# A change to a kernel

A Trainium2 kernel in raw Bass. Each change is traced through the code before it is run; then its result is given, and at the end why.

## The inputs

The reference program's inputs, by name, type and shape:

~~~text
x: float32 [16, 256, 128]
ctx_768: float32 [16, 64, 96]
mask_1x1xSxS2_bk0: bool [1, 1, 256, 64]
g_xattn: float32 [4]
g_ffn: float32 [4]
L0_xattn_Wq: float32 [128, 512]
L0_xattn_Wk: float32 [96, 512]
L0_xattn_Wv: float32 [96, 512]
L0_xattn_Wo: float32 [512, 128]
L0_xattn_bo: float32 [128]
L0_ffn_gate_w: float32 [8, 128]
L0_ffn_down_w: float32 [8, 64, 128]
L0_ffn_down_b: float32 [8, 64]
L0_ffn_up_w: float32 [8, 128, 64]
L0_ffn_up_b: float32 [8, 128]
L1_xattn_wq: float32 [128, 128]
L1_xattn_bq: float32 [128]
L1_xattn_wk: float32 [96, 128]
L1_xattn_bk: float32 [128]
L1_xattn_wv: float32 [96, 128]
L1_xattn_bv: float32 [128]
L1_xattn_wo: float32 [128, 128]
L1_xattn_bo: float32 [128]
L1_ffn_router_w: float32 [128, 8]
L1_ffn_router_b: float32 [8]
L1_ffn_we_gate: float32 [8, 128, 128]
L1_ffn_we_up: float32 [8, 128, 128]
L1_ffn_we_down: float32 [8, 128, 128]
L2_xattn_Wq: float32 [128, 1024]
L2_xattn_Wk: float32 [96, 1024]
L2_xattn_Wv: float32 [96, 1024]
L2_xattn_Wo: float32 [1024, 128]
L2_xattn_bo: float32 [128]
L2_ffn_gate_w: float32 [8, 128]
L2_ffn_gate_bias: float32 [8]
L2_ffn_w1: float32 [8, 128, 128]
L2_ffn_w3: float32 [8, 128, 128]
L2_ffn_w2: float32 [8, 128, 128]
L2_ffn_sw1: float32 [256, 128]
L2_ffn_sw3: float32 [256, 128]
L2_ffn_sw2: float32 [128, 256]
L3_xattn_ln_gamma: float32 [128]
L3_xattn_ln_beta: float32 [128]
L3_xattn_Wq: float32 [128, 1024]
L3_xattn_Wkv: float32 [96, 2048]
L3_xattn_Wo: float32 [1024, 128]
L3_xattn_bo: float32 [128]
L3_ffn_clip_x: float32 [1]
L3_ffn_clip_down: float32 [1]
L3_ffn_w_gate: float32 [352, 128]
L3_ffn_w_up: float32 [352, 128]
L3_ffn_w_down: float32 [128, 352]
~~~

## The kernel

This version passes the check below. Parts that the changes do not touch are left out, as marked.

~~~python
from collections import namedtuple
from contextlib import ExitStack
import concourse.bass as bass
from concourse import mybir
F32 = mybir.dt.float32
BF16 = mybir.dt.bfloat16
F32R = mybir.dt.float32r
U8 = mybir.dt.uint8
I32 = mybir.dt.int32
ALU = mybir.AluOpType
ACT = mybir.ActivationFunctionType
AX = mybir.AxisListType
ds = bass.ds
P = 128
BATCHES = 16
SEQ = 256
D = 128
KEYS = 64
DC = 96
TILES = BATCHES * SEQ // P
BANK = 512
# ... lines 22 to 24 left out
BN = 64
# ... lines 26 to 32 left out
        self.l, self.H, self.dh, self.K, self.scale = l, H, dh, K, dh ** -0.5
        self.C = H // 2
        self.halves = H * KEYS // BANK
        self.tile0 = TILES * l
        self.half0 = TILES * sum(b.halves for b in before)
        self.fill0 = BATCHES * sum(b.halves for b in before)
        self.small = dh < KEYS
        self.gfill0 = BATCHES * sum(b.halves for b in before if not b.small)
        self.mn0 = sum(b.H // 8 for b in before)
        self.md0 = sum(b.H // 8 for b in before if not b.small)
ATTN = []
# ... lines 44 to 53 left out
RG = 8
SLOT = 2 * P
# ... lines 56 to 62 stand in the diff
POS_OPS = 5
PICKED = {1: 8, 2: 2}
# ... lines 65 to 93 left out
class Signals:
    def __init__(self, sem):
        self.x_loaded = sem("x_loaded")
        self.small_loaded = sem("small_loaded")
# ... lines 98 to 100 left out
        self.attn_w_loaded = sem("attn_w_loaded")
# ... lines 102 to 112 left out
        self.mn_done = sem("mn_done")
# ... lines 114 to 120 stand in the diff
        self.q1_evac = sem("q1_evac")
# ... lines 122 to 125 left out
        self.add_row_made = sem("add_row_made")
# ... lines 127 to 132 left out
        self.xT_evac = sem("xT_evac")
        self.scores_done = sem("scores_done")
        self.max_done = sem("max_done")
        self.sub_done = sem("sub_done")
# ... lines 137 to 141 left out
        self.turned_evac = sem("turned_evac")
        self.out_done = sem("out_done")
        self.x_done = sem("x_done")
# ... lines 145 to 148 left out
        self.xT2_evac = sem("xT2_evac")
        self.ctx_b_done = sem("ctx_b_done")
        self.g_done = sem("g_done")
        self.g_evac = sem("g_evac")
        self.v_done = sem("v_done")
        self.v_evac = sem("v_evac")
# ... lines 155 to 170 left out
        self.router_evac = sem("router_evac")
# ... lines 172 to 175 left out
        self.rank_evac = sem("rank_evac")
# ... lines 177 to 244 left out
def is_tile(n):
    return not isinstance(n, int) or 0 <= n < TILES
def ranked(l, t):
    k, u = (t - 12) // RG, (t - 12) % RG
    return k if u == RANK_PHASE[l] and 0 <= k < 3 else None
def is_pair(n):
    return not isinstance(n, int) or 0 <= n < BATCHES // 2
def is_batch(b):
    return not isinstance(b, int) or 0 <= b < BATCHES
def done(eng, sem, n):
    if not isinstance(n, int) or n >= 0:
        eng.wait_ge(sem, n + 1)
# ... lines 257 to 262 left out
def flamingo_program(nc, io):
    with ExitStack() as ctx:
        def sb(name, shape, dt=F32):
            return ctx.enter_context(nc.sbuf_tensor(name, shape, dt))
        def ps(name, shape, dt=F32):
            return ctx.enter_context(nc.psum_tensor(name, shape, dt))
        def sem(name):
            return ctx.enter_context(nc.semaphore(name))
        S = [ps("S0", [P, 1024]), ps("S1", [P, 1024])]
        PT = ps("PT", [P, 1024])
        GV = ps("GV", [P, BANK])
        OX = ps("OX", [P, BANK])
# ... lines 275 to 281 stand in the diff
        ctxT = sb("ctxT", [P, BATCHES * KEYS])
        arena = sb("arena", [P, 12288])
        probs = arena[:, 0:4096].rearrange("p (n c) -> p n c", n=4)
        G = arena[:, 4096:8192].rearrange("p (n c) -> p n c", n=4)
        V = arena[:, 8192:10240].rearrange("p (n c) -> p n c", n=2)
# ... lines 287 to 290 left out
        wo_in = sb("wo_in", [P, 1024])
        hid3 = arena[:, :].rearrange("p (c t) -> p c t", c=3)
        M = sb("M", [P, 16, D])
        N = sb("N", [P, 16, D])
        ctx_b = sb("ctx_b", [P, 2, KEYS])
        ident = sb("ident", [P, P])
        ident_bf = sb("ident_bf", [P, P], BF16)
        ones = sb("ones", [P, P])
# ... lines 299 to 301 left out
        tg = sb("tg", [P, 8])
        bo_in = sb("bo_in", [P, 4, D])
        add_row = sb("add_row", [P, D])
        ln_g = sb("ln_g", [P, 1])
        ln_b = sb("ln_b", [P, 1])
        bq_in = sb("bq_in", [P, 1])
# ... lines 308 to 317 stand in the diff
        mask_f = sb("mask_f", [P, 2, KEYS])
# ... lines 319 to 324 left out
        xT = sb("xT", [P, 2, P])
        stats2 = sb("stats2", [P, 4, 6])
        xn2 = sb("xn2", [P, 2, D])
        nmax = sb("nmax", [P, 2, 16])
        zsum = sb("zsum", [P, 2, 16])
        zinv = sb("zinv", [P, 2, 16])
        pT = sb("pT", [P, 2, 1024])
        wd_all = sb("wd_all", [P, EXPERTS * BN])
        qT = wd_all[:, 0:2 * P].rearrange("p (a t) -> p a t", a=2)
# ... lines 334 to 431 left out
        def _(sp):
            def load(dst, src, sm):
                sp.dma_start(dst, src).then_inc(sm, 16)
# ... lines 435 to 442 stand in the diff
                    sp.dma_start(wq_in[:, 0:w], io["L1_xattn_wq"]).then_inc(s.attn_w_loaded, 16)
                    sp.dma_start(wk_in[0:DC, 0:w], io["L1_xattn_wk"]).then_inc(s.attn_w_loaded, 16)
                else:
# ... lines 446 to 456 stand in the diff
            load(gates_in[:, 4:8], io["g_ffn"].partition_broadcast(P), s.gates_loaded)
            load(clip_in[:, 0:1], io["L3_ffn_clip_x"].partition_broadcast(P), s.gates_loaded)
            load(clip_in[:, 1:2], io["L3_ffn_clip_down"].partition_broadcast(P), s.gates_loaded)
            load(bo_in[:, 0, :], io["L0_xattn_bo"].partition_broadcast(P), s.gates_loaded)
            for q in range(4):
                load(x[:, 8 * q:8 * q + 8, :], x_tok[:, 8 * q:8 * q + 8, :], s.x_loaded if q else s.x0_loaded)
            for l in range(1, 4):
                load(bo_in[:, l, :], io[f"L{l}_xattn_bo"].partition_broadcast(P), s.small_loaded)
# ... lines 465 to 471 stand in the diff
            load(mask_in[:, :, :], io["mask_1x1xSxS2_bk0"].rearrange("a b (h p) k -> p (a b h) k", p=P), s.small_loaded)
            sp.wait_ge(s.consts2, 4)
            load(wd_all[:, :], io["L0_down_T"], s.f0_loaded)
# ... lines 475 to 484 left out
            zeros = q_in[:, :, :, :].rearrange("p a c d -> p (a c d)")
# ... lines 486 to 507 left out
            def slots(l):
# ... lines 509 to 514 left out
                for j in range(SLOTS):
                    J = SLOTS * (l - 1) + j
                    sp.wait_ge(s.slot_y, J + 1)
                    sp.dma_start(sorted_rows(y_sorted, store_at, j), ys[:, J % Y_RING, :, :]).then_inc(s.y_stored[J % Y_RING], 16)
# ... lines 519 to 523 left out
            for g in range(GROUPS):
                n = 4 * group_at(3, g)
                sp.wait_ge(s.y_done, g + 1)
# ... lines 527 to 533 stand in the diff
            pool.memset(ones[:, :], 1.0).then_inc(s.consts_made, 1)
# ... lines 535 to 538 left out
            pool.memset(hmask[:, :], 1.0).then_inc(s.consts_made, 1)
# ... lines 540 to 594 left out
            def attention(a):
                def deviations(t, r):
# ... lines 597 to 608 left out
                    else:
# ... lines 610 to 613 left out
                        pool.wait_ge(s.rstd_step, NORM_STEPS * 3 + min(t + 5, TILES) + max(t, 0))
                    pool.tensor_tensor(inverse[:, r, kinds, 1], inverse[:, r, kinds, 0], neg_half[:, :].to_broadcast(wide), ALU.pow).then_inc(s.rstd_done, 1)
                def step(t, r, i, between=None):
                    T = a.tile0 + t
                    b = 2 * i + (r + 3) // 2
                    if r % 2 == 1 and is_batch(b):
# ... lines 620 to 630 stand in the diff
                            last_rows_stored(a.l - 1)
# ... lines 632 to 651 left out
                    if chunks and 0 <= t + 2 < chunks:
                        n = t + 2
                        cols = slice(256 * n, 256 * n + 256)
# ... lines 655 to 710 left out
            pool.tensor_copy(wq1, wq_in[:, 0:P]).then_inc(s.wq1_copied, 1)
            pool.wait_ge(s.out_done, TILES)
# ... lines 713 to 715 left out
            for b in range(0, BATCHES, 2):
                pool.load(picked, picks0[0:1, b:b + 2, :].rearrange("p b k -> p (b k)"))
                for n in range(4):
                    e = pool.snap(picked[n], min_val=0, max_val=EXPERTS - 1)
                    ins = pool.tensor_copy(wd_sel[:, b + n // 2, BN * (n % 2):BN * (n % 2) + BN], wd_all[:, ds(e * BN, BN)])
# ... lines 721 to 727 stand in the diff
            for v in range(8):
# ... lines 729 to 762 left out
        def _(act):
# ... lines 764 to 766 left out
            def gates():
                act.wait_ge(s.gates_loaded, GATES)
                act.activation(tg[:, :], gates_in[:, :], ACT.Tanh).then_inc(s.tg_made, 1)
                act.activation(sig[:, :], clip_in[:, :], ACT.Exp, scale=-1.0).then_inc(s.sig_exp, 1)
                act.wait_ge(s.tg_made, 1)
            def prep(a, between=None):
                K = a.K
                if between:
                    between()
# ... lines 776 to 782 stand in the diff
                        ins.then_inc(sm, 1)
# ... lines 784 to 797 stand in the diff
                    return
# ... lines 799 to 810 left out
            def attention(a):
                routed, rt0 = a.l in (1, 2), TILES * (a.l - 1)
                def step(t, r, i, between=None):
# ... lines 814 to 821 stand in the diff
                        pr = probs[:, (r + 1) % 4, 0:a.H * KEYS]
# ... lines 823 to 848 left out
                    def filled(k):
                        if r % 2 == 1:
# ... lines 851 to 855 left out
                            if a.l in (2, 3) and pair == 1 and kk == 0:
                                for J in range(SLOTS * (a.l - 1) - Y_RING, SLOTS * (a.l - 1)):
                                    act.wait_ge(s.y_stored[J % Y_RING], 16 * (J // Y_RING + 1))
                            dst = G[:, ds(2 * (pair % 2), 2), 256 * kk:256 * kk + 256]
                            act.activation(dst.rearrange("p b (h k) -> p h b k", h=4), GV[:, :].rearrange("p (h b k) -> p h b k", h=4, b=2),
                                           ACT.Copy).then_inc(s.g_evac, 1)
                            return
# ... lines 863 to 888 stand in the diff
            prep(ATTN[0], gates)
# ... lines 890 to 902 left out
            def gelu(b):
                done(act, s.up0_done, b)
                done(act, s.down0_done, b - 4)
                act.activation(h0[:, b % 4, :], S[b // 2 % 2][:, BANK * (b % 2):BANK * (b % 2) + SEQ], ACT.Gelu,
                               bias=w0col[:, 1, b:b + 1]).then_inc(s.act0_done, 1)
# ... lines 908 to 912 left out
                    gelu(b)
# ... lines 914 to 920 stand in the diff
                                         ACT.Copy if out is M else ACT.Identity, scale=scale)
                ins.then_inc(sm, 1)
            def moe(l, step):
                def one(d):
                    done(act, s.gu_done, d.k)
                    done(act, s.hid_done, d.k - 2)
                    act.activation(silu[:, d.k % 2, :], S[0][:, BANK * (d.k % 2):BANK * (d.k % 2) + BANK], ACT.Silu).then_inc(s.silu_done, 1)
# ... lines 928 to 969 left out
            def gate3(g):
                act.activation(xnT[:, ds(g * BANK, BANK)], xnT[:, ds(g * BANK, BANK)], ACT.Identity,
                               scale=sx[:, 1:2], bias=magic[:, :]).then_inc(s.x_scaled, 1)
            def integers_x(g):
# ... lines 974 to 977 left out
                act.activation(xq[:, ds(g, 1), :].rearrange("p a t -> p (a t)"), xnT[:, ds(g * BANK, BANK)], ACT.Identity,
                               bias=neg_magic[:, :]).then_inc(s.xq_made, 1)
# ... lines 980 to 1004 left out
            def integers_h(g):
# ... lines 1006 to 1008 left out
                act.activation(hq[:, g % 2, :, :], hid3[:, :, g * BANK:(g + 1) * BANK], ACT.Identity, bias=neg_magic[:, :]).then_inc(s.hq_made, 1)
# ... lines 1010 to 1015 left out
        @block.vector
# ... lines 1017 to 1033 stand in the diff
                routed = a.l in (1, 2)
                def normalised(n, slot):
                    return token_rows[a.l][:, n, 0:D] if routed and n < SPARSE else xn2[:, slot, :]
                def tokens(n):
                    return x[:, ds(tile(a.l, n), 1), :].rearrange("p a d -> p (a d)")
                def step(t, r, i, between=None):
                    def second_norm():
                        if is_tile(t - 2):
                            T, q = a.tile0 + t - 2, (r + 3) % 4
# ... lines 1043 to 1046 left out
                    def first_norm():
                        n = t + 4
                        if is_tile(n):
                            T = a.tile0 + n
                            dve.wait_ge(s.rstd_done, NORM_STEPS * a.l + t + 5)
# ... lines 1052 to 1061 stand in the diff
                            dve.tensor_tensor(xt, OX[:, 2 * P:3 * P], xt, ALU.add).then_inc(s.x_done, 1)
                    if is_tile(t + 4):
# ... lines 1064 to 1066 left out
                    if is_tile(t - 1):
                        dve.wait_ge(s.x_done, a.tile0 + t)
# ... lines 1069 to 1074 left out
                    if is_tile(t - 1):
                        dve.bn_stats(stats2[:, (r + 3) % 4, :], xt).then_inc(s.stats2_done, 1)
                    if is_tile(t + 4):
                        dve.wait_ge(s.stats_done, a.tile0 + t + 5)
                    if is_tile(t - 1):
                        dve.wait_ge(s.stats2_done, a.tile0 + t)
                    n = t + 2
# ... lines 1082 to 1089 stand in the diff
                        dve.bn_aggr(moments[:, r, 1, :], stats2[:, (r + 3) % 4, :]).then_inc(s.mv2_done, 1)
                    if is_tile(n):
                        dve.wait_ge(s.max_done, T + 1)
                        done(dve, s.turned, a.half0 + a.halves * (n - 4) + a.halves - 1)
                        dve.tensor_tensor(probs[:, j, 0:W].rearrange("p (h k) -> p h k", h=H), sc,
                                          nmax[:, p, 0:H].unsqueeze(2).to_broadcast([P, H, KEYS]), ALU.add).then_inc(s.sub_done, 1)
# ... lines 1096 to 1098 left out
                    if is_tile(n):
                        T, p, j = a.tile0 + n, (r + 1) % 2, (r + 1) % 4
# ... lines 1101 to 1413 left out
            def up_weights(b):
                if b % 2 == 0:
                    dve.load(picked, picks0[0:1, b:b + 2, :].rearrange("p b k -> p (b k)"))
                for k in range(2):
                    rows = slice(BN * k, BN * k + BN)
# ... lines 1419 to 1421 left out
            def add0(b):
                done(dve, s.down0_done, b)
                xb = x[:, 2 * b:2 * b + 2, :].rearrange("p t d -> p (t d)")
# ... lines 1425 to 1431 stand in the diff
                    if b + 3 < BATCHES:
# ... lines 1433 to 1439 left out
            dve.wait_ge(s.x0_done, BATCHES)
# ... lines 1441 to 1677 left out
        def _(pe):
            def mm(out, lhsT, rhs, start=True, stop=True):
                return pe.matmul(out, lhsT, rhs, start=start, stop=stop)
# ... lines 1681 to 1692 left out
            def prep(a):
                K = a.K
                pe.wait_ge(s.attn_w_loaded, W_LOADS[a.l])
                if a.l == 0:
                    pe.wait_ge(s.ctxT_evac, 2)
                for q in range(a.H // 8):
                    heads = [(h, slice(P * (h // 2 % 4), P * (h // 2 % 4) + P), slice(64 * (h % 2), 64 * (h % 2) + 64))
                             for h in range(8 * q, 8 * q + 8)]
                    for h, cols, rows in heads:
                        c = h // 2
                        ins = mm(m_banks[q][h % 2][0:K, cols], wk_in[rows, c * K:c * K + K], wq_in[rows, c * P:c * P + P])
                    ins.then_inc(s.m_done, 1)
                    for h, cols, rows in heads:
                        c = h // 2
                        ins = mm(n_banks[q][h % 2][0:K, cols], wv_in[rows, c * K:c * K + K], wo_in[rows, c * P:c * P + P])
                    ins.then_inc(s.mn_done, 1)
                if a.l == 0:
                    keep_busy(WARM_MN, S[0])
                pe.wait_ge(s.m_evac, a.mn0 + a.H // 8)
                pe.wait_ge(s.n_evac, a.mn0 + a.H // 8)
            def fold(a, n):
                q, K = n // 2, a.K
# ... lines 1715 to 1722 left out
                for h in range(8 * q, 8 * q + 8):
                    c, rows = h // 2, slice(64 * (h % 2), 64 * (h % 2) + 64)
# ... lines 1725 to 1728 left out
            def rank(l, k):
# ... lines 1730 to 1737 left out
                mm(out, ones[0:1, :], base_row[:, :, :], start=False).then_inc(s.rank_done, 1)
            def keys1():
                K = DC + 1
# ... lines 1741 to 1755 stand in the diff
                def step(t, r, i, between=None):
                    n = t + 2
                    if is_tile(n):
                        T, p = a.tile0 + n, r % 2
                        gb = 2 * i + (r + 2) // 2
                        pe.wait_ge(s.xT_evac, T + 1)
                        done(pe, s.sub_done, T - 2)
                        if a.small:
                            pe.wait_ge(s.q1_evac, n + 1)
                            pe.wait_ge(s.kbd_made, gb + 1)
                        else:
                            pair = i + (r + 2) // 4
                            pe.wait_ge(s.g_evac, a.gfill0 + 2 * a.halves * pair + 2 * a.halves)
                            gs = ds(2 * (pair % 2) + ((r + 2) // 2) % 2, 1)
                        for k in range(a.halves):
                            o = S[p][:, BANK * k:BANK * k + BANK]
                            cols = slice(BANK * k, BANK * k + BANK)
                            if a.small:
                                rows = slice(64 * k, 64 * k + 64)
                                ins = mm(o, qT[rows, p, :], G[rows, ((r + 2) // 2) % 2, 0:BANK])
                            else:
                                ins = mm(o, xT[:, p, :], G[:, gs, cols].rearrange("p a c -> p (a c)"), stop=a.l != 3)
                            if a.l == 3:
# ... lines 1779 to 1785 stand in the diff
                                done(pe, s.xT_evac, a.tile0 + min(t + 2, TILES - 1))
                                done(pe, s.xT2_evac, a.tile0 + max(min(t - 4, TILES - 1), -1))
                                if routed:
                                    done(pe, s.router_evac, rt0 + max(t - 5, -1))
                                if routed and ranked(a.l, t - 1) is not None:
                                    pe.wait_ge(s.rank_evac, 3 * (a.l - 1) + ranked(a.l, t - 1) + 1)
                        else:
                            pe.wait_ge(s.x_done, a.tile0 + t)
# ... lines 1794 to 1806 left out
                    if is_tile(t + 3):
                        pe.wait_ge(s.xn_done, a.tile0 + t + 4)
                        pe.transpose(OX[:, 0:P], xn[:, (r + 3) % 2, :], ident[:, :]).then_inc(s.xT_done, 1)
                    if is_tile(t - 3):
# ... lines 1811 to 1816 stand in the diff
                            if a.small or not is_pair(pair):
                                return
                            if k == 0:
                                done(pe, s.v_evac, a.fill0 + a.halves * (2 * i + (r + 3) // 2) - 1)
                                if isinstance(t, int) and t == FIRST + 2:
                                    done(pe, s.g_evac, a.gfill0 + kk - 1)
                                if a.l == 0:
                                    pe.wait_ge(s.ctxT_evac, 2)
                            else:
                                done(pe, s.g_evac, a.gfill0 + 2 * a.halves * pair + kk - 1)
                            for h in range(4):
                                ins = mm(GV[:, P * h:P * h + P], M[0:K, 4 * kk + h, :], ctxT[0:K, ds(group_at(a.l, pair) * P, P)])
                            ins.then_inc(s.g_done, 1)
                        else:
                            b = 2 * i + (r + 2) // 2
                            if not is_batch(b):
                                return
                            par = ((r + 2) // 2) % 2
# ... lines 1835 to 1853 stand in the diff
                        done(pe, s.turned_evac, a.half0 + a.halves * (t - 1) + k)
# ... lines 1855 to 1858 left out
                    def output():
                        vb = 2 * i + r // 2
                        pe.wait_ge(s.v_evac, a.fill0 + a.halves * vb + a.halves)
                        if is_tile(t + 3):
                            pe.wait_ge(s.xT_evac, a.tile0 + t + 4)
                        if is_tile(t - 3):
                            pe.wait_ge(s.xT2_evac, a.tile0 + t - 2)
                        if routed and is_tile(t - 4):
                            pe.wait_ge(s.router_evac, rt0 + t - 3)
                        if routed and ranked(a.l, t) is not None:
                            pe.wait_ge(s.rank_evac, 3 * (a.l - 1) + ranked(a.l, t) + 1)
                        for c in range(a.C):
                            if c % 4 == 0:
                                done(pe, s.turned_evac, a.half0 + a.halves * t + c // 4)
                            ins = mm(OX[:, 2 * P:3 * P], pT[:, r % 2, P * c:P * c + P], V[:, (r // 2) % 2, P * c:P * c + P],
                                     start=(c == 0), stop=(c == a.C - 1))
                        ins.then_inc(s.out_done, 1)
                    if isinstance(t, int) and t in DRAIN:
# ... lines 1877 to 1884 stand in the diff
                        turn(0)
                    if is_tile(t) and a.halves == 2:
# ... lines 1887 to 1905 stand in the diff
            step = attention(ATTN[0])
# ... lines 1907 to 1909 left out
            pe.wait_ge(s.xT2_evac, TILES)
            pe.wait_ge(s.f0_loaded, F0)
            pe.wait_ge(s.small_loaded, SMALL)
            pe.wait_ge(s.n_evac, ATTN[2].mn0)
# ... lines 1914 to 1926 left out
            for k in range(2):
                rows = slice(BN * k, BN * k + BN)
# ... lines 1929 to 1964 left out
            def moe(l, step):
                E = ffn_tiles[l]
# ... lines 1967 to 2071 left out
                for n, d in enumerate(last):
# ... lines 2073 to 2076 left out
                        beside(step, OPENING_EXPERT[l][d.e], next_gate_up)
# ... lines 2078 to 2094 stand in the diff
            for n in range(3):
                if n == 2:
# ... lines 2097 to 2100 left out
            mm(GV[:, 0:D], ones[:, :], row_d[:, :]).then_inc(s.q3_rs, 1)
# ... lines 2102 to 2124 left out
            down3(1, 1)
            with pe.Fori(1, 4) as i:
# ... lines 2127 to 2133 stand in the diff
ROUTE = {"pooled": 1, "exp0_ready": 3, "second0_ready": 8, "picked0": 10, "gates0": 20}
Q3 = {"inverses": 6, "weights": 10, "x_scale": 3, "h_scale": 3 + GROUPS + 2}
_INS = ["x", "ctx_768", "mask_1x1xSxS2_bk0", "g_xattn", "g_ffn",
# ... lines 2137 to 2143 stand in the diff
        "L3_xattn_ln_gamma", "L3_xattn_ln_beta", "L3_xattn_Wo", "L3_xattn_bo",
        "L3_ffn_clip_x", "L3_ffn_clip_down", "L3_ffn_w_gate", "L3_ffn_w_up", "L3_ffn_w_down"]
def kernel(**inputs):
# ... lines 2147 to 2149 left out
    nc = bacc.Bacc("TRN2", target_bir_lowering=False, num_devices=1)
# ... lines 2151 to 2162 stand in the diff
        wq = np.asarray(inputs[f"L{l}_xattn_Wq"])
        if l == 3:
            wk, wv = np.split(np.asarray(inputs["L3_xattn_Wkv"]), 2, axis=1)
# ... lines 2166 to 2173 left out
        laid_out[name] = inputs[name]
    for name in laid_out:
        a = np.ascontiguousarray(laid_out[name])
        arrays[f"in_{name}"] = a
        io[name] = nc.dram_tensor(f"in_{name}", a.shape, mybir.dt.from_np(a.dtype), kind="ExternalInput").ap()
    io["out"] = nc.dram_tensor("out", (BATCHES, SEQ, D), F32, kind="ExternalOutput").ap()
# ... lines 2180 to 2182 left out
~~~

## The check

Each version is built for the chip and then run in the instruction-level simulator with its race detector on. The run must end, and the outputs must be finite and agree with the reference within bounds. A version can fail by a data race, a semaphore race, a deadlock, NaN or inf, wrong values, a read of memory that it has not written, or a refusal by the build. The simulator fills memory that was never written with NaN and refuses most reads of bytes that still belong to an earlier tile.

## Change 1, to the kernel above

~~~diff
--- before.py
+++ after.py
@@ -56,7 +56,7 @@
 CAP = SPARSE * P + SLOT
 SLOTS = 2 * SPARSE * P // SLOT + EXPERTS - 1
 ROW = D + 1
-X_RING, Y_RING = 6, 4
+X_RING, Y_RING = 10, 4
 SCATTER_FROM = {1: 20, 2: 21}
 PICK_OPS, PICK0 = {1: 19, 2: 26}, {1: 20, 2: 96}
 LAST_PICK0 = {1: PICK0[1] + 3 * 19, 2: PICK0[2] + 3 * 26}
@@ -114,7 +114,8 @@
         self.m_done = sem("m_done")
         self.m_evac = sem("m_evac")
         self.n_evac = sem("n_evac")
-        self.kvm_made = sem("kvm_made")
+        self.attn_done = sem("attn_done")
+        self.attn_evac = sem("attn_evac")
         self.kT_done = sem("kT_done")
         self.wq1_copied = sem("wq1_copied")
         self.q1_done = sem("q1_done")
@@ -275,7 +276,6 @@
         halves = lambda t: (t[:, 0:BANK], t[:, BANK:2 * BANK])
         m_banks = [halves(PT), halves(S[0])]
         n_banks = [(GV[:, :], OX[:, :]), halves(S[1])]
-        n1_banks = [halves(S[1]), (GV[:, :], S[0][:, 0:BANK])]
         x = sb("x", [P, TILES, D])
         xnT_wide = sb("xnT", [P, SPARSE + TILES * P])
         xnT = xnT_wide[:, SPARSE:]
@@ -308,10 +308,11 @@
         hmask = sb("hmask", [P, 16])
         half_heads = sb("half_heads", [P, 8])
         bq_scaled = sb("bq_scaled", [P, 1])
-        wvT1 = sb("wvT1", [P, DC + 1])
         table = sb("table", [P, 1])
-        kvm_a = arena[:, 10368:10368 + 8 * (DC + 1)].rearrange("p (h k) -> p h k", h=8)
-        kvm_b = arena[:, 11392:11392 + 8 * (DC + 1)].rearrange("p (h k) -> p h k", h=8)
+        v_blocks_in = arena[0:DC + 1, 10368:10880]
+        v_blocks = N[0:DC + 1, 0:4, :].rearrange("p h d -> p (h d)").rearrange("p (e c) -> p e c", e=2)
+        wo1 = N[:, 4, :]
+        attnT = N[:, 5:7, :]
         kT = M[:, 0:8, :].rearrange("p h d -> p (h d)")
         wq1 = M[:, 8, :]
         mask_in = sb("mask_in", [P, 2, KEYS], U8)
@@ -435,8 +436,10 @@
             def attention_weights(a):
                 l = a.l
                 if l:
-                    sp.wait_ge(s.mn_done, a.mn0)
+                    sp.wait_ge(s.mn_done, a.md0)
                 if l == 2:
+                    sp.wait_ge(s.kT_done, 2)
+                    sp.wait_ge(s.n_evac, a.mn0)
                     sp.wait_ge(s.wq1_copied, 1)
                 w = a.H * a.dh
                 if l == 1:
@@ -446,11 +449,12 @@
                     sp.dma_start(wq_in[:, 0:w], io[f"L{l}_q_T"]).then_inc(s.attn_w_loaded, 16)
                     sp.dma_start(wk_in[:, 0:w * DC // P], io[f"L{l}_k_T"]).then_inc(s.attn_w_loaded, 16)
                     sp.dma_start(wv_in[:, 0:w * DC // P], io[f"L{l}_v_T"]).then_inc(s.attn_w_loaded, 16)
-                wo = io[f"L{l}_xattn_Wo"] if l != 1 else io["L1_xattn_wo"]
+                wo = io[f"L{l}_xattn_Wo"] if l != 1 else io["L1_o_rows"]
                 sp.dma_start(wo_in[:, 0:w].rearrange("p (c n) -> p c n", n=D),
                              wo.rearrange("(c p) n -> p c n", p=P)).then_inc(s.attn_w_loaded, 16)
                 if l == 1:
                     sp.dma_start(wk_in[DC:DC + 1, 0:P], io["L1_xattn_bk"].rearrange("(a n) -> a n", a=1)).then_inc(s.attn_w_loaded, 16)
+                    sp.dma_start(v_blocks_in, io["L1_v_blocks"]).then_inc(s.attn_w_loaded, 16)
             sp.dma_start(ctx_in[:, :, :], io["ctx_768"].rearrange("b k d -> (b k) d").rearrange("(n p) d -> p n d", p=P)).then_inc(s.ctx_loaded, 16)
             attention_weights(ATTN[0])
             load(gates_in[:, 0:4], io["g_xattn"].partition_broadcast(P), s.gates_loaded)
@@ -465,7 +469,6 @@
             load(ln_g[:, :], io["L3_xattn_ln_gamma"].rearrange("(p a) -> p a", a=1), s.small_loaded)
             load(ln_b[:, :], io["L3_xattn_ln_beta"].rearrange("(p a) -> p a", a=1), s.small_loaded)
             load(bq_in[:, :], io["L1_xattn_bq"].rearrange("(p a) -> p a", a=1), s.small_loaded)
-            load(wvT1[:, :], io["L1_v_T"], s.small_loaded)
             load(router_b[:, :], io["L1_ffn_router_b"].partition_broadcast(P), s.small_loaded)
             load(gbias[:, :], io["L2_ffn_gate_bias"].partition_broadcast(P), s.small_loaded)
             load(gwT[:, :, :].rearrange("p a e -> p (a e)"), io["gates_T"], s.small_loaded)
@@ -527,7 +530,7 @@
                 sp.dma_start(out_tok[:, n:n + 4, :], x[:, n:n + 4, :]).then_inc(stored[g % 2], 16)
             for n in range(2):
                 sp.wait_ge(stored[n], 16 * (GROUPS // 2))
-        W_LOADS = [64, 128, 192, 256]
+        W_LOADS = [64, 144, 208, 272]
         @block.gpsimd
         def _(pool):
             pool.memset(ident[:, :], 0.0).then_inc(s.consts_made, 1)
@@ -620,11 +623,6 @@
                         par = ((r + 3) // 2) % 2
                         done(pool, s.v_done, a.fill0 + a.halves * (b - 2) + a.halves - 1)
                         pool.tensor_copy(ctx_b[0:DC + 1, par, :], ctxT[0:DC + 1, ds(batch_at(a.l, b) * KEYS, KEYS)]).then_inc(s.ctx_b_done, 1)
-                    if a.l == 0 and isinstance(t, int) and t in (25, 27):
-                        pool.wait_ge(s.small_loaded, SMALL)
-                        half, heads = (kvm_a, slice(0, 8)) if t == 25 else (kvm_b, slice(8, 16))
-                        pool.tensor_tensor(half[:, :, :], wvT1[:, :].unsqueeze(1).to_broadcast([P, 8, DC + 1]),
-                                           hmask[:, heads].unsqueeze(2).to_broadcast([P, 8, DC + 1]), ALU.mult).then_inc(s.kvm_made, 1)
                     deviations(t, r)
                     if a.l in (2, 3):
                         if t == -2:
@@ -721,7 +719,6 @@
                     if n % 2:
                         ins.then_inc(s.wd_made, 1)
             pool.wait_ge(s.m_evac, ATTN[2].mn0)
-            pool.wait_ge(s.mn_done, ATTN[2].mn0)
             step = attention(ATTN[1])
             opening(step)
             straight(step)
@@ -776,7 +773,7 @@
                 for q in range(a.H // 8):
                     for out, banks, sm, func, scale in ((M, m_banks[q], s.m_evac, ACT.Copy, a.scale),
                                                         (N, n_banks[q], s.n_evac, ACT.Identity, tg[0:K, a.l:a.l + 1])):
-                        act.wait_ge(s.m_done if out is M else s.mn_done, (a.md0 if out is M else a.mn0) + q + 1)
+                        act.wait_ge(s.m_done if out is M else s.mn_done, a.md0 + q + 1)
                         by_parity = out[0:K, 8 * q:8 * q + 8, :].rearrange("p (c e) d -> p e c d", e=2)
                         for e in range(2):
                             ins = act.activation(by_parity[:, e, :, :], banks[e][0:K, :].rearrange("p (c d) -> p c d", d=D), func, scale=scale)
@@ -784,14 +781,11 @@
             def keys1(q):
                 act.wait_ge(s.kT_done, q + 1)
                 act.activation(kT[:, BANK * q:BANK * q + BANK], S[0][:, BANK * q:BANK * q + BANK], ACT.Copy).then_inc(s.m_evac, 1)
-            def values1(q):
-                a1 = ATTN[1]
-                act.wait_ge(s.mn_done, a1.mn0 + q + 1)
-                by_parity = N[0:a1.K, 8 * q:8 * q + 8, :].rearrange("p (c e) d -> p e c d", e=2)
-                for e in range(2):
-                    ins = act.activation(by_parity[:, e, :, :], n1_banks[q][e][0:a1.K, :].rearrange("p (c d) -> p c d", d=D),
-                                         ACT.Identity, scale=tg[0:a1.K, 1:2])
-                ins.then_inc(s.n_evac, 1)
+            def values1():
+                act.wait_ge(s.attn_w_loaded, W_LOADS[1])
+                act.activation(N[0:DC + 1, 0:4, :].rearrange("p h d -> p (h d)"), v_blocks_in, ACT.Copy).then_inc(s.n_evac, 1)
+            def output1():
+                act.activation(wo1, wo_in[:, 0:D], ACT.Copy).then_inc(s.n_evac, 1)
             def route_exponential(l, t):
                 k, u = (t - 12) // 8, (t - 12) % 8
                 if t < 12 or k > 2:
@@ -814,8 +808,10 @@
                     if a.l == 0 and isinstance(t, int):
                         if t in (32, 33):
                             keys1(t - 32)
-                        if t in (34, 35):
-                            values1(t - 34)
+                        if t == 34:
+                            values1()
+                        if t == 35:
+                            output1()
                     n = t + 1
                     if is_tile(n):
                         done(act, s.sub_done, a.tile0 + n)
@@ -863,26 +859,34 @@
                         b = 2 * i + (r + 2) // 2
                         if not is_batch(b):
                             return
-                        done(act, s.v_done, a.fill0 + a.halves * b + k)
+                        done(act, s.v_done, a.fill0 + a.halves * b + (1 if a.small else k))
+                        if a.small:
+                            act.activation(V[:, ((r + 2) // 2) % 2, 0:2 * P], S[(r + 1) % 2][:, BANK:BANK + 2 * P], ACT.Copy).then_inc(s.v_evac, 2)
+                            return
                         if k == 0:
                             done(act, s.out_done, a.tile0 + 2 * b - 3)
                         act.activation(V[:, ((r + 2) // 2) % 2, BANK * k:BANK * k + BANK], GV[:, :], ACT.Copy).then_inc(s.v_evac, 1)
-                    if a.halves == 2:
+                    if a.halves == 2 and not a.small:
                         filled(0)
                     n = t
                     if is_tile(n):
                         for k in range(a.halves):
                             done(act, s.turned, a.half0 + a.halves * n + k)
-                            done(act, s.out_done, a.tile0 + n - 2)
+                            if not a.small:
+                                done(act, s.out_done, a.tile0 + n - 2)
                             act.activation(pT[:, r % 2, BANK * k:BANK * k + BANK], PT[:, BANK * k:BANK * k + BANK],
                                            ACT.Copy).then_inc(s.turned_evac, 1)
                     if a.small and is_tile(t + 3):
                         done(act, s.q1_done, t + 3)
                         done(act, s.scores_done, a.tile0 + t + 1)
-                        act.activation(qT[:, (r + 3) % 2, :], GV[:, 0:P], ACT.Identity, scale=a.scale, bias=bq_scaled[:, :]).then_inc(s.q1_evac, 1)
+                        act.activation(qT[:, (r + 3) % 2, :], (GV if t < 0 else S[(r + 1) % 2])[:, 0:P], ACT.Identity, scale=a.scale, bias=bq_scaled[:, :]).then_inc(s.q1_evac, 1)
                     if between:
                         between()
                     filled(a.halves - 1)
+                    if a.small and is_tile(t):
+                        done(act, s.attn_done, t)
+                        done(act, s.out_done, a.tile0 + t - 2)
+                        act.activation(attnT[:, r % 2, :], GV[:, 0:P], ACT.Copy).then_inc(s.attn_evac, 1)
                     if routed:
                         route_exponential(a.l, t)
                 return step
@@ -914,7 +918,7 @@
             def fold_evac(a, n):
                 out, sm, made, scale = ((M, s.m_evac, s.m_done, a.scale), (N, s.n_evac, s.mn_done, tg[0:DC, a.l:a.l + 1]))[n % 2]
                 q = n // 2
-                act.wait_ge(made, (a.md0 if out is M else a.mn0) + q + 1)
+                act.wait_ge(made, a.md0 + q + 1)
                 by_parity = out[0:DC, 8 * q:8 * q + 8, :].rearrange("p (c e) d -> p e c d", e=2)
                 for e in range(2):
                     ins = act.activation(by_parity[:, e, :, :], (GV, OX)[e][0:DC, :].rearrange("p (c d) -> p c d", d=D),
@@ -1017,17 +1021,14 @@
         def _(dve):
             dve.memset(ctxT[DC:P, :], 1.0).then_inc(s.ctx_ones, 1)
             def prep(a):
-                if a.l:
-                    dve.wait_ge(s.add_row_made, 2 * a.l)
-                dve.tensor_scalar(add_row[:, :], bo_in[:, a.l, :], tg[:, a.l:a.l + 1], 1.0 if a.small else 1.0 / a.H, ALU.mult, ALU.mult).then_inc(s.add_row_made, 1)
-                dve.wait_ge(s.add_row_made, 2 * a.l + 1)
+                n = 2 * max(a.l - 1, 0)
+                if n:
+                    dve.wait_ge(s.add_row_made, n)
+                dve.tensor_scalar(add_row[:, :], bo_in[:, a.l, :], tg[:, a.l:a.l + 1], 1.0 / a.H, ALU.mult, ALU.mult).then_inc(s.add_row_made, 1)
+                dve.wait_ge(s.add_row_made, n + 1)
                 row = N[DC:DC + 1, 0:a.H, :]
                 bias = add_row[DC:DC + 1, :].unsqueeze(1).to_broadcast([1, a.H, D])
-                if a.small:
-                    dve.wait_ge(s.n_evac, a.mn0 + a.H // 8)
-                    dve.tensor_tensor(row[:, 0, :], row[:, 0, :], add_row[DC:DC + 1, :], ALU.add).then_inc(s.add_row_made, 1)
-                else:
-                    dve.tensor_copy(row, bias).then_inc(s.add_row_made, 1)
+                dve.tensor_copy(row, bias).then_inc(s.add_row_made, 1)
             def attention(a):
                 H = a.H
                 W = H * KEYS
@@ -1052,10 +1053,22 @@
                             done(dve, s.xT_done, T - 2)
                             dve.tensor_scalar(xn[:, r % 2, :], tokens(n), moments[:, r, 0, 0:1],
                                               inverse[:, r, 0, 1:2], ALU.subtract, ALU.mult).then_inc(s.xn_done, 1)
+                    def score_max():
+                        n = t + 2
+                        if is_tile(n):
+                            p = r % 2
+                            dve.wait_ge(s.scores_done, a.tile0 + n + 1)
+                            dve.tensor_reduce(nmax[:, p, 0:H], S[p][:, 0:W].rearrange("p (h k) -> p h k", h=H), AX.X, ALU.max,
+                                              negate=True).then_inc(s.max_done, 1)
+                    if a.small:
+                        score_max()
                     if is_tile(t - 1):
                         T, xt = a.tile0 + t - 1, tokens(t - 1)
                         dve.wait_ge(s.out_done, T + 1)
-                        if a.l == 3:
+                        if a.small:
+                            dve.scalar_tensor_tensor(out=xt, in0=GV[:, 0:P], scalar=tg[:, 1:2], in1=xt,
+                                                     op0=ALU.mult, op1=ALU.add).then_inc(s.x_done, 1)
+                        elif a.l == 3:
                             dve.scalar_tensor_tensor(out=xt, in0=OX[:, 2 * P:3 * P], scalar=mask_row[:, (r + 1) % 2:(r + 1) % 2 + 1], in1=xt,
                                                      op0=ALU.add, op1=ALU.add).then_inc(s.x_done, 1)
                         else:
@@ -1082,8 +1095,8 @@
                     if is_tile(n):
                         T, p, j = a.tile0 + n, r % 2, (r + 2) % 4
                         sc = S[p][:, 0:W].rearrange("p (h k) -> p h k", h=H)
-                        dve.wait_ge(s.scores_done, T + 1)
-                        dve.tensor_reduce(nmax[:, p, 0:H], sc, AX.X, ALU.max, negate=True).then_inc(s.max_done, 1)
+                        if not a.small:
+                            score_max()
                     if is_tile(t + 4):
                         dve.bn_aggr(moments[:, r, 0, :], stats[:, r, :]).then_inc(s.mv_done, 1)
                     if is_tile(t - 1):
@@ -1425,7 +1438,6 @@
                 dve.tensor_tensor(xb, PT[:, BANK * (b % 2):BANK * (b % 2) + SEQ], xb, ALU.add).then_inc(s.x0_done, 1)
             for b in range(3):
                 up_weights(b)
-            prep(ATTN[1])
             step1 = attention(ATTN[1])
             for b in range(BATCHES):
                 def batch():
@@ -1741,15 +1753,6 @@
                 pe.wait_ge(s.attn_w_loaded, W_LOADS[1])
                 for q in range(2):
                     mm(S[0][:, BANK * q:BANK * q + BANK], wk_in[0:K, 0:P], ctxT[0:K, BANK * q:BANK * q + BANK]).then_inc(s.kT_done, 1)
-            def values1(q):
-                K = DC + 1
-                pe.wait_ge(s.kvm_made, q + 1)
-                if q == 1:
-                    pe.wait_ge(s.m_evac, ATTN[1].mn0 + 1)
-                for h in range(8):
-                    cols = slice(P * (h // 2), P * (h // 2) + P)
-                    ins = mm(n1_banks[q][h % 2][0:K, cols], (kvm_a, kvm_b)[q][:, h, :], wo_in[:, 0:P])
-                ins.then_inc(s.mn_done, 1)
             def attention(a):
                 H, K = a.H, a.K
                 routed, rt0 = a.l in (1, 2), TILES * (a.l - 1)
@@ -1779,7 +1782,13 @@
                                 ins = mm(o.rearrange("p (h k) -> p h k", h=8), ident_bf[:, :],
                                          mask_add[:, p, :].unsqueeze(1).to_broadcast([P, 8, KEYS]), start=False)
                         ins.then_inc(s.scores_done, 1)
-                    if is_tile(t + 3) or is_tile(t - 3) or (routed and is_tile(t - 4)):
+                    if a.small:
+                        done(pe, s.xT_evac, a.tile0 + min(t + 2, TILES - 1))
+                        done(pe, s.xT2_evac, a.tile0 + max(min(t - 4, TILES - 1), -1))
+                        done(pe, s.router_evac, max(t - 5, -1))
+                        if ranked(a.l, t - 1) is not None:
+                            pe.wait_ge(s.rank_evac, ranked(a.l, t - 1) + 1)
+                    elif is_tile(t + 3) or is_tile(t - 3) or (routed and is_tile(t - 4)):
                         if isinstance(t, int):
                             done(pe, s.x_done, a.tile0 + min(t - 1, TILES - 1))
                             if not is_tile(t - 1):
@@ -1811,6 +1820,30 @@
                         pe.wait_ge(s.xn2_done, a.tile0 + t - 2)
                         src = token_rows[a.l][:, t - 3, 0:D] if routed and t - 3 < SPARSE else xn2[:, (r + 1) % 2, :]
                         pe.transpose(OX[:, P:2 * P], src, ident[:, :]).then_inc(s.xT2_done, 1)
+                    def output1():
+                        out = GV[:, 0:P]
+                        pe.wait_ge(s.attn_evac, t)
+                        mm(out, ones[0:1, :], bo_in[0:1, 1, :], stop=False)
+                        mm(out, attnT[:, (r + 1) % 2, :], wo1, start=False).then_inc(s.out_done, 1)
+                    def values1():
+                        b = 2 * i + (r + 2) // 2
+                        if r % 2 == 1 or not is_batch(b):
+                            return
+                        pe.wait_ge(s.ctx_b_done, BATCHES + b + 1)
+                        done(pe, s.v_evac, a.fill0 + 2 * b - 1)
+                        for e in range(2):
+                            ins = mm(S[(r + 1) % 2][64 * e:64 * e + 64, BANK:BANK + 2 * P], ctx_b[0:DC + 1, ((r + 2) // 2) % 2, :], v_blocks[:, e, :])
+                        ins.then_inc(s.v_done, 2)
+                    def heads1():
+                        pe.wait_ge(s.v_evac, a.fill0 + 2 * (2 * i + r // 2) + 2)
+                        done(pe, s.x_done, a.tile0 + t - 1)
+                        for c in range(8):
+                            if c % 4 == 0:
+                                done(pe, s.turned_evac, a.half0 + 2 * t + c // 4)
+                            rows = slice(32 * (c % 4), 32 * (c % 4) + 32)
+                            ins = mm(GV[rows, 0:P], V[:, (r // 2) % 2, 32 * c:32 * c + 32], pT[:, r % 2, P * c:P * c + P],
+                                     start=c < 4, stop=c >= 4)
+                        ins.then_inc(s.attn_done, 1)
                     def fill(k):
                         if r % 2 == 1:
                             pair, kk = i + (r + 5) // 4, k + (a.halves if r == 1 else 0)
@@ -1835,19 +1868,16 @@
                             if k == 0:
                                 pe.wait_ge(s.ctx_b_done, BATCHES * a.l + b + 1)
                                 m = b + 1 if not isinstance(b, int) else min(b + 1, BATCHES - 1)
-                                if a.small:
-                                    pe.wait_ge(s.q1_evac, t + 3)
-                                else:
-                                    done(pe, s.g_evac, a.gfill0 + a.halves * m + a.halves - 1)
+                                done(pe, s.g_evac, a.gfill0 + a.halves * m + a.halves - 1)
                             else:
                                 done(pe, s.v_evac, a.fill0 + a.halves * b + k - 1)
-                                if a.small:
-                                    pe.wait_ge(s.q1_evac, t + 4)
                             rhs = N[0:DC + 1, 8 * k:8 * k + 8, :].rearrange("p (c e) d -> p e c d", e=2)
                             for e in range(2):
                                 ins = mm(GV[64 * e:64 * e + 64, :].rearrange("p (c d) -> p c d", d=D), ctx_b[0:DC + 1, par, :], rhs[:, e, :, :])
                             ins.then_inc(s.v_done, 1)
-                    if a.halves == 2:
+                    if a.small and is_tile(t - 1):
+                        output1()
+                    if a.halves == 2 and not a.small:
                         fill(0)
                     def turn(k):
                         pe.wait_ge(s.probs_done, a.tile0 + t + 1)
@@ -1877,8 +1907,6 @@
                         pe.wait_ge(s.sub_done, a.tile0 + TILES - 1)
                         if a.l == 0 and t == 31:
                             keys1()
-                        elif a.l == 0 and t in (33, 34):
-                            values1(t - 33)
                         else:
                             keep_busy(WARM_DRAIN, S[0][:, 0:P] if a.l else S[1][:, 0:P])
                     if is_tile(t):
@@ -1887,19 +1915,22 @@
                         turn(1)
                     if a.small and is_tile(t + 3):
                         pe.wait_ge(s.xT_evac, a.tile0 + t + 4)
-                        if r % 2 == 0:
-                            done(pe, s.v_evac, a.fill0 + a.halves * (2 * i + (r + 2) // 2))
+                        q1 = GV if t < 0 else S[(r + 1) % 2]
+                        if t < 0:
+                            done(pe, s.q1_evac, t + 2)
                         else:
-                            done(pe, s.v_evac, a.fill0 + a.halves * (2 * i + (r + 1) // 2) + a.halves - 1)
-                        mm(GV[:, 0:P], wq1, xT[:, (r + 3) % 2, :]).then_inc(s.q1_done, 1)
+                            done(pe, s.sub_done, a.tile0 + t + 1)
+                        mm(q1[:, 0:P], wq1, xT[:, (r + 3) % 2, :]).then_inc(s.q1_done, 1)
                     if between:
                         between()
-                    if not a.small:
+                    if a.small:
+                        values1()
+                        if is_tile(t):
+                            heads1()
+                    else:
                         fill(a.halves - 1)
-                    if is_tile(t):
-                        output()
-                    if a.small:
-                        fill(1)
+                        if is_tile(t):
+                            output()
                 return step
             prep(ATTN[0])
             pe.wait_ge(s.add_row_made, 2)
@@ -2078,17 +2109,16 @@
                     else:
                         next_gate_up()
                     down(d)
-            pe.wait_ge(s.add_row_made, 4)
             straight(step1)
             step2 = attention(ATTN[2])
             moe(1, step2)
             pe.wait_ge(s.hid_done, k0[2])
-            pe.wait_ge(s.add_row_made, 6)
+            pe.wait_ge(s.add_row_made, 4)
             straight(step2)
             step3 = attention(ATTN[3])
             moe(2, step3)
             pe.wait_ge(s.hid_done, k_end)
-            pe.wait_ge(s.add_row_made, 8)
+            pe.wait_ge(s.add_row_made, 6)
             straight(step3)
             pe.wait_ge(s.q_step, Q3["weights"])
             pe.wait_ge(s.q_round, 27)
@@ -2127,7 +2157,7 @@
                 for r in range(2):
                     down3(2 * i + r, r)
 GATES = 5 * 16
-SMALL = 11 * 16
+SMALL = 10 * 16
 F0 = 5 * 16
 WARM_UP, WARM_WEIGHTS, WARM_MN, WARM_DRAIN = 8, 2, 6, 2
 WARM_POOLED, WARM_PICKS, WARM_COLUMNS = 4, 14, 6
@@ -2137,7 +2167,7 @@
         "L0_xattn_Wo", "L0_xattn_bo",
         "L0_ffn_down_b", "L0_ffn_up_b",
         "L1_xattn_wq", "L1_xattn_bq", "L1_xattn_wk", "L1_xattn_bk",
-        "L1_xattn_wo", "L1_xattn_bo",
+        "L1_xattn_bo",
         "L1_ffn_router_w", "L1_ffn_router_b", "L1_ffn_we_gate", "L1_ffn_we_up", "L1_ffn_we_down",
         "L2_xattn_Wo", "L2_xattn_bo",
         "L2_ffn_gate_bias",
@@ -2151,12 +2181,19 @@
     arrays, io = {}, {}
     laid_out = {
         "gates_T": np.concatenate([np.asarray(inputs["L0_ffn_gate_w"]).T, np.asarray(inputs["L2_ffn_gate_w"]).T], axis=1),
-        "L1_v_T": np.concatenate([np.asarray(inputs["L1_xattn_wv"]), np.asarray(inputs["L1_xattn_bv"])[None, :]], axis=0).T,
+        "L1_o_rows": np.asarray(inputs["L1_xattn_wo"]).reshape(2, 4, 16, D).transpose(1, 0, 2, 3).reshape(P, D),
+        "L1_v_blocks": np.zeros((DC + 1, 2, 8, 32), np.float32),
         "L0_down_T": np.asarray(inputs["L0_ffn_down_w"]).transpose(2, 0, 1).reshape(D, EXPERTS * BN),
         "L0_up_T": np.asarray(inputs["L0_ffn_up_w"]).transpose(2, 0, 1).reshape(BN, EXPERTS * D),
     }
     def by_head_pair(w):
         return w.T.reshape(-1, P, w.shape[0]).transpose(1, 0, 2).reshape(P, -1)
+    wv1 = np.concatenate([np.asarray(inputs["L1_xattn_wv"]), np.asarray(inputs["L1_xattn_bv"])[None, :]], axis=0).reshape(DC + 1, 8, 2, 8)
+    for e in range(2):
+        for c in range(8):
+            at = 16 * (c // 4) + 8 * e
+            laid_out["L1_v_blocks"][:, e, c, at:at + 8] = wv1[:, c, e, :]
+    laid_out["L1_v_blocks"] = laid_out["L1_v_blocks"].reshape(DC + 1, 512)
     def by_expert(w, shared):
         return np.concatenate([w.transpose(2, 0, 1), shared.reshape(2, P, D).transpose(2, 0, 1)], axis=1).reshape(D, -1)
     for l in (0, 2, 3):
~~~

### Trace

1. The hunks, in order.
 - `X_RING` goes from 6 to 10.
 - Semaphore `kvm_made` goes; `attn_done` and `attn_evac` come.
 - `n1_banks`, `wvT1`, `kvm_a`, `kvm_b` go. `v_blocks_in` (arena columns 10368:10880), `v_blocks` (N heads 0..3), `wo1` (N 4) and `attnT` (N 5, 6) come.
 - sp: weight waits on `md0`, a wait on `kT_done` and `n_evac`, one more L1 load. `W_LOADS` and `SMALL` follow.
 - pool: the kvm products and one `mn_done` wait go.
 - act: `values1`, `output1`; V evacuated from bank 1 of S; q1 evacuated from S; `attnT` evacuated from GV.
 - dve: `prep` counts; `score_max` moves earlier for the small layer; the residual reads GV.
 - pe: `output1`, `values1`, `heads1`; q1 in S; changed waits.
 - Host: `L1_o_rows`, `L1_v_blocks`.

2. Load counts. Layer 1 loads wq, wk, wo, bk and now v_blocks. That is 5 x 16 = 80, so 64 + 80 = 144, then 208 and 272 as written. `wvT1` leaves `small_loaded`, hence 10 x 16. Counts agree.

3. `add_row_made`. Layer 0 gives 1, 2. Layer 2 has n = 2*(2-1) = 2, giving 3, 4. Layer 3 has n = 4, giving 5, 6. PE waits for 4 and 6. `prep(ATTN[1])` is gone on dve. These close.

4. `mn_done` and `n_evac`. Layer 1 no longer increments `mn_done`, so `md0`, which skips the small layer, is the right base in sp, `prep` and `fold_evac`. `n_evac` still rises by 2 for layer 1 (act `values1` at t = 34, `output1` at t = 35), which fits `mn0` with H = 16. sp waits `n_evac` at `a.mn0` for l = 2, so `wo_in` is not overwritten before `wo1` is copied.

5. Layout of the head products. `heads1` takes V columns 32c:32c+32 and writes GV rows 32*(c%4). The host puts head 2c+e at 16*(c//4)+8e of those 32, zeros elsewhere. The out row is therefore 32*(c%4) + 16*(c//4) + 8e + d. `L1_o_rows` reshapes to (2,4,16,D) and transposes to (1,0,2,3), the same order. c < 4 starts each 32-row quadrant once and c >= 4 accumulates. The Trainium skill's PSUM page says the zero region is bank x quadrant, so the four groups do not clear each other.

6. GV in layer 1. Is the attention product overwritten too early? `output1` at step t waits `attn_evac` at t, covering tile t-1. `heads1` waits `done(pe, s.x_done, a.tile0 + t - 1)`, after dve read GV. q1 of tile 2 in GV (t = -1) is evacuated before scores at t = 0, which wait `q1_evac` 3. `attnT` slot t%2 is rewritten after `out_done` of tile t-2. GV closes.

7. S, entry side of `values1`. Step t even writes `S[(r + 1) % 2][..., BANK:BANK + 2 * P]`, the bank that held the second half of tile t+1's scores. For t >= 0 the q1 just before waited `sub_done` for tile t+1. Last trip: t = 28 gives b = 15, with t+3 = 31 a tile, so the wait is present. At t = -2, b = 0, no tile -1 exists. The entry side is ordered.

8. S, exit side. Question: what holds the next scores until act has read the V product? Take t = 4, r = 0, i = 1. PE: q1 of tile 7 into S[1] bank 0 columns 0:128; `values1` with b = 2 + 1 = 3 into S[1] bank 1 columns 0:256; `heads1` for tile 4. Then step t = 5, r = 1: n = 7, p = 1, and scores write S[1][:, 0:512] and then, with k = 1, S[1][:, 512:1024]. The second matmul covers the V product's bank on all partitions.

9. The waits between them on PE.
 - `heads1` at t = 4 waits `v_evac` at fill0 + 2*(2*1 + 0) + 2 = fill0 + 6, which is batches 0..2. Batch 3 would need fill0 + 8.
 - It also waits `x_done` of tile 3 and `turned_evac` of tile 4; act issues the latter before its V evacuation of this step.
 - Step 5 scores wait `xT_evac` for tile 7 (already waited before q1), `sub_done` for tile 5, `kbd_made` for gb = 2 + 3//2 = 3 (already met for tile 6 in step 4), and `q1_evac` at 8.
 None is `v_evac` at fill0 + 8.

10. Does `q1_evac` 8 imply the V evacuation? Act in step t = 4 runs in this order: turned_evac; `act.activation(qT[...]).then_inc(s.q1_evac, 1)` for tile 7; `between()`; `filled(a.halves - 1)`, which reads S[1][:, BANK:BANK + 2*P] and increments `v_evac` by 2. The increment that releases PE comes before the read of bank 1. In-order issue on act does not help, since the signal belongs to the earlier instruction.

11. Could another chain contain it? `sub_done` for tile 5 comes from dve and its maximum, before the V product was written. `xT_evac` for tile 7 precedes q1. `attn_done`/`attn_evac` for tile 4 come after `filled` on act, but PE waits on that only in `output1`, which stands after the step-5 scores. The `xT2_evac`, `router_evac` and `rank_evac` waits also stand after the scores. The scores' own waits are printed complete, so no hidden wait sits between. The removed code kept V in GV, which scores never touch, so this pairing is new.

12. First trip check: t = -2, b = 0 goes into S[1] bank 1; t = -1 scores of tile 1 write S[1] and wait `q1_evac` 2, issued by act in step -2 before `filled`. `heads1` does not run there at all, so even fewer waits stand between. The same hole recurs for every batch.

13. The consequence. PE writes S[p] bank 1 while act may be reading it, with all four quadrants shared. The PSUM page says such an access pair raises `PSUM_COLLISION` and that software must order it by bank x quadrant. If PE wins, V also receives scores.

14. Remaining places. The dve `score_max` move puts the S read before the residual and only needs `scores_done`. Arena columns 10368:10880 and the ring that grows with `X_RING` have their other users in omitted lines; nothing printed contradicts them. The v_blocks operands are legal: K = 97, N = 256, one bank.

15. Weighing. Counts, layouts and GV hold. The score write over the V product in bank 1 of S is unordered against act's read, at every even step of layer 1. No wait closes it, so the race detector is expected to report it ahead of any value comparison. Wrong values are the second possibility.

Verdict before the run: it fails with a data race (chance of passing: 7 in 100).

### Result

The version failed with a data race.

~~~text
PsumBankConflict: PSUM bank conflict (core 0): Activation READ(S1) and the earlier PE WRITE(S1) both use PSUM bank 3, partitions 0-31, and nothing orders them: the earlier instruction is PE instruction #606 and engine Activation is only synchronized with PE instructions through #604.
Prior Instruction I-13291 :  PE Matmult out=[dt.float32@S1_set+512:[[1024, 128], [1, 512]]] in=[dt.float32@arena_set+790528:[[12288, 64], [1, 512]], dt.float32@wd_all_set+32896:[[512, 64], [1, 128]]] start_tensor_calc=True stop_tensor_calc=True tile_size=(64, 128) tile_position=(64, 0)  update:S[scores_done]++1
Current Instruction I-4781 : ACT Activation out=[dt.float32@arena_set+8192:[[12288, 128], [1, 256]]] in=[dt.float32@S1_set+512:[[1024, 128], [1, 256]], 0, 1, 0] func=ActivationFunctionType.Copy  update:S[v_evac]+=2
~~~

## Trying a fix

Steps 8 to 12 find it; step 12 fits the message. PE #606, writing S1+512 with `scores_done`, is the `k = 1` score of tile 1; Activation, synchronized only through #604, is still reading batch 0's V product, pending `v_evac`. Odd-step scores must wait for that batch's `v_evac`.

~~~diff
--- before.py
+++ after.py
@@ -1767,4 +1767,6 @@
                             pe.wait_ge(s.q1_evac, n + 1)
                             pe.wait_ge(s.kbd_made, gb + 1)
+                            if r % 2 == 1:
+                                pe.wait_ge(s.v_evac, a.fill0 + 2 * gb + 2)
                         else:
                             pair = i + (r + 2) // 4
~~~

At odd steps `gb` is the batch of the preceding `values1`: 0 at t = -1, 3 at t = 5, 15 at t = 29. The counts `fill0 + 2`, `fill0 + 8` and `fill0 + 32` therefore cover its read. Even steps score into S[0], which holds no V product. What ACT waits for before it evacuates V does not need these scores, so no printed cycle arises. The `between()` work and the arena users in left-out lines remain the risk, since a second fault may be hidden there. Chance of passing: 72 in 100.

The patched version passed the check.

The message lists PE's write as the earlier instruction and ACT's read as the current one. The words "is still reading" in the try therefore put them the wrong way round: in that run the score write came first. The pass confirms that odd-step scores ordered after the newest `v_evac` satisfy the check; the patched version was not run on a chip. The wait cures the fault, since it counts the reader itself. It also holds back the `k = 0` score, whose bank has no V product, so that overlap is given up. A wait only before `k = 1` would keep it. The arena users in left-out lines were not examined.

## Why change 1 failed

The deciding rule, stated by the message and the Trainium skill's PSUM page: two engines on one bank and quadrant need ordering. Before the change the V product lay in GV, which scores never write, so `q1_evac` did not have to cover its reader. A chip could be harmed: accesses that overlap collide, which gives status 1004 and mostly wrong reads, and a score write that lands first replaces V. Not run on a chip.

The trace in hindsight. The forecast before the run was right, by the real cause. Steps 8 to 10 decided it, and step 12 found the trip that the message most likely shows.

Step 15 is false in "at every even step of layer 1". Products exist only at the sixteen even steps t = -2 to 28; at t = 30, b = 2*7 + 2 = 16 is no batch.

Step 14 left the arena range and `X_RING` to omitted lines. The patched version keeps both, which settles those doubts for the simulator only. The run shows nothing of the wrong values named second, since the race was reported first.

To carry over. When a product moves into a PSUM bank that another stream reuses, find the wait of the bank's next writer on the evacuation itself, or on something that is ordered after it. A signal from an earlier instruction on the evacuating engine, such as `q1_evac` here, does not cover it.
